# A change to a kernel

A Trainium2 kernel in Tile. Each change is traced through the code before it is run; then its result is given, and at the end why.

## The kernel

This version passes the check below. Parts that the changes do not touch are left out, as marked.

~~~python
import math
from contextlib import ExitStack
import concourse.bass as bass
import concourse.tile as tile
from concourse import bass_isa, mybir
from concourse.bass import ts
from concourse._compat import with_exitstack
F32 = mybir.dt.float32
F32R = mybir.dt.float32r
I32 = mybir.dt.int32
I16 = mybir.dt.int16
U16 = mybir.dt.uint16
# ... lines 13 to 15 left out
AX = mybir.AxisListType
PSUM = bass.MemoryType.PSUM
DRAM = bass.MemoryType.DRAM
P = 128
NH = 16
DK = 32
HG = 4
LN_EPS = 1e-5
QMAX16 = 32767.0
SCALE_MIN = 1e-12
WBLOCK = 32
U16_ONE = 65536.0
SPLIT = 4096.0
# ... lines 29 to 34 stand in the diff
OVER_ALL = QMAX16 + 32.0
@with_exitstack
def tile_xattn_ffn(
    ctx: ExitStack,
    tc: tile.TileContext,
    x: bass.AP,
    cx: bass.AP,
    wq: bass.AP,
# ... lines 43 to 51 left out
    out: bass.AP,
):
    nc = tc.nc
    B, S, D = x.shape
    SK = cx.shape[1]
    FF = w_gate.shape[0]
    ND = D // P
# ... lines 59 to 65 stand in the diff
    const = ctx.enter_context(tc.tile_pool(name="const", bufs=1))
    dram = ctx.enter_context(tc.tile_pool(name="dram", bufs=1, space=DRAM))
    ident = const.tile([P, P], F32, name="ident")
    ahead = ctx.enter_context(tc.tile_pool(name="ahead", bufs=2))
    mhalf = const.tile([P, NQ], F32, name="mhalf")
# ... lines 71 to 77 stand in the diff
    x1_d = [dram.tile([NQ, P, D], F32, name=f"x1_{b}") for b in range(B)]
    g_d = dram.tile([B, P, 2, NF, S // 2], F32, name="g_d")
    B_LAST = B - 3
    u_d, p_d = (dram.tile([B - 1, P, 2, NF, S // 2], F32, name=f"{n}_d") for n in "up")
    u_last, p_last = (dram.tile([P, 2, NF, S // 2], F32, name=f"{n}_last") for n in "up")
    def row_stats(pool, t, mv, nm):
        st = pool.tile([P, 6], F32, tag="ln_st", name=f"st_{nm}", bufs=4)
        nc.vector.bn_stats(st, t)
        nc.vector.bn_aggr(mv, st)
    def inverse_std(pool, var, rstd, nm):
        ve, r0, h = (
            pool.tile([P, NQ], F32, tag=f"ln_{k}", name=f"{k}_{nm}")[:, : var.shape[1]]
            for k in ("ve", "r0", "h")
        )
        nc.gpsimd.tensor_scalar(ve, var, LN_EPS, None, ALU.add)
# ... lines 93 to 95 left out
        nc.gpsimd.tensor_scalar(h, h, -0.5, 1.5, ALU.mult, ALU.add)
        nc.gpsimd.tensor_tensor(rstd, r0, h, ALU.mult)
    class WeightBlock:
        def __init__(self, pool, bank, w, o, keep, nm):
            self.pool, self.bank, self.w, self.o, self.keep = pool, bank, w, o, keep
            self.nm, self.tag, self.I = f"{nm}_{o}", nm, w.shape[1]
        def load(self):
            self.wt = self.pool.tile(
                [P, self.I], F32, tag=f"raw_{self.tag}", name=f"wt_{self.nm}", bufs=1
            )
            nc.sync.dma_start(self.wt, self.w[ts(self.o, P), :])
        def quantize(self):
# ... lines 108 to 111 left out
            nc.vector.tensor_reduce(s, wb, AX.X, ALU.max, apply_absolute_value=True)
# ... lines 113 to 115 left out
            q = pool.tile([P, I], I16, tag=f"q_{tag}", name=f"wq_{nm}", bufs=1)
            qb = q.rearrange("p (n k) -> p n k", k=WBLOCK)
            nc.vector.tensor_tensor(
                qb, wb, r.unsqueeze(2).to_broadcast([P, nb, WBLOCK]), ALU.mult
            )
            nc.vector.tensor_scalar(q, q, 7.0, -8.0, ALU.min, ALU.max)
            nc.vector.tensor_tensor(
                wb, qb, s.unsqueeze(2).to_broadcast([P, nb, WBLOCK]), ALU.mult
            )
        def turn(self, c):
            tp = self.bank(f"tp_{self.nm}_{c}")
            for i in range(4):
                nc.tensor.transpose(tp[:, ts(i, P)], self.wt[:, ts(4 * c + i, P)], ident)
            def rest():
                hf = self.wt[:, ts(c, 512)]
                hi = hf.bitcast(I32)
                lo, mix = (
                    self.pool.tile([P, 512], F32, tag=f"rot_{k}", name=f"w{k}_{self.nm}_{c}", bufs=2)
                    for k in "ta"
                )
                nc.vector.tensor_scalar(hi, tp.bitcast(I32), HI_BITS, None, ALU.bitwise_and)
                nc.vector.tensor_tensor(lo, tp, hf, ALU.subtract)
                nc.scalar.mul(lo, lo, SPLIT)
                nc.gpsimd.tensor_tensor(mix, lo, hf, ALU.subtract)
                for k, t in enumerate((mix, lo, hf)):
                    self.keep(c, k, t)
            return rest
    with ExitStack() as at:
        p1 = at.enter_context(tc.tile_pool(name="at_1", bufs=2))
        wpool = at.enter_context(tc.tile_pool(name="at_w", bufs=1))
        p2 = at.enter_context(tc.tile_pool(name="at_2", bufs=2))
        at.enter_context(tc.manual_schedule(engines={ENG.PE, ENG.DVE, ENG.Activation}))
        ps_w = at.enter_context(tc.tile_pool(name="ps_w", bufs=3, space=PSUM))
        ps_st = at.enter_context(tc.tile_pool(name="ps_st", bufs=2, space=PSUM))
        ps_sm = at.enter_context(tc.tile_pool(name="ps_sm", bufs=1, space=PSUM))
        def load_weight(w, nm, pool):
            t = pool.tile([P, ND, D], F32, name=nm, bufs=1)
            nc.sync.dma_start(t, w.rearrange("(c p) e -> p c e", p=P))
# ... lines 154 to 165 stand in the diff
        def rotate(dst, ps, cos, sin, nm):
            n = ps.shape[1]
            v = (lambda y: y.rearrange("p (b k) -> p b k", k=SK)) if len(cos.shape) == 3 else (
                lambda y: y)
            t = p2.tile([P, S], F32, tag="rot_t", name=f"rt_{nm}")[:, :n]
            nc.vector.stream_shuffle(t, ps, pairs)
            a = p2.tile([P, S], F32, tag="rot_a", name=f"ra_{nm}")[:, :n]
            nc.vector.tensor_tensor(v(a), v(ps), cos, ALU.mult)
            nc.gpsimd.tensor_tensor(v(t), v(t), sin, ALU.mult)
            nc.gpsimd.tensor_tensor(dst, v(a), v(t), ALU.add)
        class Keys:
            def __init__(self, c):
                self.c = c
                self.cT = p1.tile([P, ND, SKC], F32, tag="cT", name=f"cT_{c}", bufs=1)
                self.vt = p1.tile([SK, BC, D], F32, tag="vt", name=f"vt_{c}")
                self.kT = p1.tile([P, NG, BC, P], F32, tag="kT", name=f"kT_{c}")
                if c == 0:
# ... lines 183 to 254 stand in the diff
                self.ao = p2.tile([P, NG, S], F32, tag="ao", name=f"ao_{self.b}")
                self.sm = ps_sm.tile([P, S], F32, tag="sm", name=f"sm_{self.b}")
                self.e = {}
            def scores(self, g, kT):
                b, qT = self.b, self.qs[g]
                self.st = [
                    ps_st.tile([P, 2, S], F32, tag="st", name=f"st_{b}_{g}_{i}") for i in range(2)
                ]
                for h in range(HG):
                    nc.tensor.matmul(
                        self.st[h // 2][:, h % 2, :], lhsT=kT[ts(h, DK), g, b % BC, :],
                        rhs=qT[ts(h, DK), :], start=True, stop=True, skip_group_check=True,
                    )
                self.mt = mts[(b * NG + g) % 2]
                for i in range(2):
                    nc.vector.tensor_reduce(
                        self.mt[:, 2 * i : 2 * i + 2, 0, :],
                        self.st[i].rearrange("p h (c j) -> p h c j", j=DK),
                        AX.X, ALU.max, apply_transpose=True,
                    )
                nc.vector.tensor_copy(self.mt[:, :, 1, :], self.mt[:, :, 0, :])
            def maxima(self, g):
                nm = f"{self.b}_{g}"
                tp = bank(f"tm_{nm}")[:, :P]
                nc.tensor.transpose(tp, self.mt.rearrange("p h k c -> p (h k c)"), ident)
                mx = p2.tile([P, DK], F32, tag="mx", name=f"mx_{nm}")
                nc.vector.tensor_reduce(
                    mx, tp.rearrange("p (a i) -> p i a", i=DK), AX.X, ALU.max
                )
                hl = p2.tile([P, DK], F32R, tag="mh", name=f"mh_{nm}")
                nc.vector.tensor_copy(hl, mx)
                lower_half(hl, mx, low_m)
                t = p2.tile([P, NB, DK], F32R, tag="nm", name=f"nm_{nm}", bufs=1)
                nc.vector.tensor_tensor(
                    t, hl.bitcast(F32).unsqueeze(1).to_broadcast([P, NB, DK]),
                    nrow.unsqueeze(2).to_broadcast([P, NB, DK]), ALU.mult,
                )
                self.nm = t.rearrange("p c i -> p (c i)")
            def exponentials(self, g):
                for h in range(HG):
                    nc.tensor.matmul(
                        self.st[h // 2][:, h % 2, :], lhsT=ones[ts(h, DK), :],
                        rhs=self.nm[ts(h, DK), :],
                        start=False, stop=True, skip_group_check=True,
                    )
                self.e[g] = []
                for i in range(2):
                    e = p2.tile([SK, 2, S], F32, tag="e", name=f"e_{self.b}_{g}_{i}", bufs=4)
                    nc.scalar.activation(e, self.st[i][:SK], AF.Exp)
                    self.e[g].append(e)
            def values(self, g, vt):
                b, e = self.b, self.e.pop(g)
                pv = bank(f"pv_{b}_{g}")
                for h in range(HG):
                    nc.tensor.matmul(
                        pv[ts(h, DK), :], lhsT=vt[:, b % BC, ts(g * HG + h, DK)],
                        rhs=e[h // 2][:, h % 2, :], start=True, stop=True,
                    )
                for h in range(HG):
                    nc.tensor.matmul(
                        self.sm[ts(h, DK), :], lhsT=sel[:SK, g, :], rhs=e[h // 2][:, h % 2, :],
                        start=(g == 0), stop=(g == NG - 1), skip_group_check=True,
                    )
                nc.scalar.copy(self.ao[:, g, :], pv)
            def reciprocals(self, part=slice(0, S)):
                if part.start == 0:
                    self.rc = p2.tile([P, S], F32, tag="rc", name=f"rc_{self.b}", bufs=1)
                    self.rh = p2.tile([P, S], F32R, tag="raw_wg", name=f"rh_{self.b}", bufs=1)
                nc.vector.reciprocal(self.rc[:, part], self.sm[:, part])
                nc.scalar.copy(self.rh[:, part], self.rc[:, part])
            def lower_reciprocals(self, part=slice(0, S)):
                lower_half(self.rh[:, part], self.rc[:, part], low_r)
            def divide(self, g, part=slice(0, S)):
                n = part.stop - part.start
                ps = bank(f"rp_{self.b}_{g}_{part.start}")[:, :n]
                nc.tensor.matmul(
                    ps, lhsT=rep[:, g, :], rhs=self.rh[:, part], start=True, stop=True
# ... lines 332 to 349 stand in the diff
            def end(self):
# ... lines 351 to 370 stand in the diff
        wk_sb = load_weight(wk, "wk_sb", p1)
        cos_q = p1.tile([P, S], F32, name="cos_q", bufs=1)
# ... lines 373 to 379 stand in the diff
            eye := bank("eye")[:, :P], lhsT=swap, rhs=swap, start=True, stop=True
        )
        nc.scalar.copy(ident, eye)
        sign = wpool.tile([P, 1], F32, name="sign")
        nc.vector.tensor_reduce(sign, swap, AX.X, ALU.add, negate=True)
        pairs = [i ^ 1 for i in range(32)]
        ones = wpool.tile([P, P], F32R, name="ones")
        nc.vector.tensor_scalar(ones, swap, 0.0, 1.0, ALU.mult, ALU.add)
        row = wpool.tile([P, DK], F32, name="row")
        nc.vector.tensor_reduce(
            row, ident.rearrange("p (h r) -> p r h", r=DK), AX.X, ALU.add
        )
        nrow = wpool.tile([P, NB], F32, name="nrow")
        nc.vector.tensor_tensor(nrow, row[:, :NB], row[:, NB:], ALU.add)
        nc.vector.tensor_scalar(nrow, nrow, -1.0, None, ALU.mult)
        low_m = wpool.tile([P, 1], F32, name="low_m")
        nc.vector.tensor_reduce(low_m, row[:, NB:], AX.X, ALU.add, negate=True)
        low_r = wpool.tile([P, 1], F32, name="low_r")
        nc.vector.tensor_reduce(
            low_r, row.rearrange("p (a k r) -> p k a r", k=2, r=NG)[:, 1], AX.XY, ALU.add,
            negate=True,
        )
        def lower_half(hl, t, low):
            nc.vector.scalar_tensor_tensor(
                out=hl, in0=hl.bitcast(F32), scalar=low, in1=t, op0=ALU.mult, op1=ALU.add
            )
        sel = wpool.tile([P, NG, DK], F32, name="sel")
        nc.vector.memset(sel, 0.0)
        for g in range(NG):
            nc.vector.memset(sel[:, g, :].rearrange("p (a k) -> p a k", k=NG)[:, :, g], 1.0)
        two_rows = wpool.tile([P, HG, NG], F32, name="two_rows")
        by_head = ident.rearrange("p (h r) -> p h r", r=DK)
        nc.vector.tensor_tensor(two_rows, by_head[:, :, :NG], by_head[:, :, NG : 2 * NG], ALU.add)
        rep = wpool.tile([P, NG, P], F32R, name="rep")
        for h in range(HG):
            for g in range(NG):
                nc.vector.tensor_copy(
                    rep[:, g, ts(h, DK)],
                    two_rows[:, h, g : g + 1].to_broadcast([P, DK]),
                )
        mts = [wpool.tile([P, HG, 2, NB], F32, name=f"mt{i}") for i in range(2)]
        cos_k = p1.tile([P, SK], F32, name="cos_k", bufs=1)
        sin_k = p1.tile([P, SK], F32, name="sin_k", bufs=1)
# ... lines 423 to 430 stand in the diff
            )
        first = [ahead.tile([P, 2, D], F32, tag="a", name=f"first_{i}") for i in range(2)]
        def first_tokens(q):
            t = first[q // 2][:, q % 2, :]
            nc.sync.dma_start(t, x1_d[0][q])
# ... lines 436 to 483 stand in the diff
                elif old:
                    old.values(NG - 1, keys[(b - 1) // BC].vt)
                here.exponentials(g)
                if weight and g == 2:
# ... lines 488 to 540 stand in the diff
        last.lower_reciprocals(halves[0])
        for g in range(NG):
            last.divide(g, halves[0])
# ... lines 544 to 565 stand in the diff
                idle, lhsT=ones, rhs=rep.rearrange("p g m -> p (g m)"), start=True, stop=True
            )
    H = S // 2
    N2 = NF // 2
    small = ctx.enter_context(tc.tile_pool(name="small", bufs=1, reuse_waits="tile"))
    ff = ctx.enter_context(tc.tile_pool(name="ff", bufs=1, reuse_waits="tile"))
    ps_tp = ctx.enter_context(tc.tile_pool(name="psf_tp", bufs=2, space=PSUM, reuse_waits="tile"))
    max_g = small.tile([P, NCH], F32, name="max_g")
    top_g = small.tile([P, NCH], F32, name="top_g")
    max_u = small.tile([P, NCH], F32, name="max_u")
    rows = small.tile([P, 2 * NCH], F32, name="rows")
    ones = small.tile([2, P], F32, name="ones")
# ... lines 578 to 588 stand in the diff
        nc.vector.tensor_reduce(m1, line[:n, :P], AX.X, ALU.max)
        m2 = small.tile([n, n], F32, name=f"diag_{nm}")
        nc.vector.tensor_scalar(m2, ident[:n, :n], m1, None, ALU.mult)
        every = bank(f"every_{nm}")
        nc.tensor.matmul(every[:, :n], lhsT=ones[:n, :], rhs=m2, start=True, stop=True)
        ma = small.tile([P, n], F32, name=f"most_{nm}")
        nc.vector.tensor_copy(ma, every[:, :n])
        return ma
    def scale_of(m, factor, nm):
        s = small.tile([P, 1], F32, name=f"scale_{nm}")
        nc.vector.tensor_scalar(s, m, factor, 1.0 / QMAX16, ALU.mult, ALU.mult)
        nc.vector.tensor_scalar(s, s, SCALE_MIN, None, ALU.max)
        r = small.tile([P, 1], F32, name=f"inv_{nm}")
        nc.vector.reciprocal(r, s)
        return s, r
    class Pieces:
        def __init__(self, pool, tag, shape, bufs, nm):
            self.mix, self.lo, self.hi = (
                pool.tile(shape, F32R, tag=f"{tag}{k}", name=f"{tag}{k}_{nm}", bufs=bufs)
                for k in ("m", "l", "h")
            )
        def all(self):
            return (self.mix, self.lo, self.hi)
    class Weights:
        def __init__(self, w_d, nm):
            self.w_d, self.nm, self.made = w_d, nm, {}
        def load(self, fs, ks=(0, 1, 2)):
            for f in fs:
                p = self.made.setdefault(f, {})
                for k in ks:
                    t = ff.tile([P, 512], F32R, tag=f"w{k}", name=f"{self.nm}_{f}_{k}", bufs=13)
                    nc.sync.dma_start(t.bitcast(F32), self.w_d[:, f, k, :])
                    p[k] = t
    def split_high(p, q, engine=nc.vector):
        engine.tensor_scalar(as_runs(p.hi, q), q, TO_256, TO_256, ALU.add, ALU.subtract)
    def split_low(p, q, mix=True):
        nc.vector.tensor_tensor(
            as_runs(p.lo, q), q, as_runs(p.hi, q).bitcast(F32), ALU.subtract
        )
        if mix:
            split_mix(p)
    def split_mix(p):
        nc.vector.scalar_tensor_tensor(
            out=p.mix, in0=p.lo.bitcast(F32), scalar=-SPLIT, in1=p.hi.bitcast(F32),
            op0=ALU.mult, op1=ALU.add,
# ... lines 634 to 636 left out
    def sums(ps, j, n, ks, lhs, rhs):
        for k in ks:
            for i in range(n):
                nc.tensor.matmul(
                    ps[:, j, :], lhsT=lhs(j, i)[k], rhs=rhs(j, i)[k],
                    start=(k == 0 and i == 0), stop=(k != 1 and i == n - 1),
                    skip_group_check=True,
# ... lines 644 to 657 left out
        for _ in range(n):
            nc.tensor.matmul(t[:, :P], lhsT=ident, rhs=ident, start=True, stop=True)
    with ExitStack() as gu:
        ps_mm = gu.enter_context(tc.tile_pool(name="psf_mm", bufs=3, space=PSUM, reuse_waits="tile"))
# ... lines 662 to 664 left out
        class Tokens:
# ... lines 666 to 672 left out
            def low(self, d, mix=True):
# ... lines 674 to 676 left out
            def short_mixes(self, pool, ds):
                if ds[0] == 0:
                    self.n = pool.tile([P, ND, S], I16, tag="xn", name=f"xn_{self.nm}", bufs=1)
                for d in ds:
                    nc.scalar.mul(self.n[:, d, :], self.p[d].mix.bitcast(F32), 1.0 / 256.0)
                if ds[-1] == ND - 1:
                    nc.sync.dma_start(xn_d[self.b], self.n)
            def fetch(self):
                self.room()
                nc.sync.dma_start(self.q, xq_d[self.b])
                self.n = xpool.tile([P, ND, S], I16, tag="xn", name=f"xn_{self.nm}", bufs=1)
                nc.sync.dma_start(self.n, xn_d[self.b])
            def mix(self, d):
                nc.scalar.mul(self.p[d].mix, self.n[:, d, :], 256.0)
        class Chunk:
            def __init__(self, w, x, b, f):
                self.w, self.x, self.b, self.f = w, x, b, f
                self.nm = f"{w.nm}_{b}_{f}"
            def begin(self):
                self.ps = ps_mm.tile([P, 2, S], F32, tag="mm", name=f"mm_{self.nm}")
                lhs = lambda j, d: self.w.made[2 * self.f + j][0][:, ts(d, P)]
                for d in range(ND):
                    for j in range(2):
                        nc.tensor.matmul(
                            self.ps[:, j, :], lhsT=lhs(j, d), rhs=self.x.p[d].mix,
                            start=(d == 0), stop=(d == ND - 1), skip_group_check=True,
                        )
            def divide(self):
                nc.scalar.mul(self.ps, self.ps, MIXED)
            def rest(self):
                for j in range(2):
                    sums(
                        self.ps, j, ND, (1, 2),
                        lambda j, d: {k: p[:, ts(d, P)] for k, p in self.w.made[2 * self.f + j].items()},
                        lambda j, d: self.x.p[d].all(),
                    )
            def out(self, dst):
                self.t = xpool.tile([P, 2, 2, H], F32, tag="t", name=f"t_{self.nm}", bufs=3)
                nc.scalar.copy(self.t, halves(self.ps))
                nc.sync.dma_start(part(dst, self.b, self.f), self.t)
            def largest(self, maxes, **how):
                i = self.b * N2 + self.f
                nc.vector.tensor_reduce(maxes[:, i : i + 1], self.t, AX.XYZ, ALU.max, **how)
# ... lines 720 to 724 left out
        xs = {0: Tokens(0, "g")}
        def load(b):
            xs[b] = Tokens(b, "g")
            xs[b].x1 = wp.tile([P, NQ, D], F32, tag="x1t", name=f"x1t_{b}", bufs=1)
            nc.sync.dma_start(xs[b].x1, x1_d[b].rearrange("q p d -> p q d"))
        wg.load(range(4), (0,))
# ... lines 731 to 737 stand in the diff
            nc.vector.tensor_scalar(
                xs[0].q[:, 2 * i : 2 * i + 2], t.rearrange("p q (d t) -> p q d t", t=P),
                r_x, None, ALU.mult,
            )
        def normalize(b, qs):
            for q in qs:
                nc.gpsimd.tensor_scalar(
                    xs[b].x1[:, q, :], xs[b].x1[:, q, :],
                    ln_mv[:, b, q, 0:1], ln_rstd[:, b, q : q + 1], ALU.subtract, ALU.mult,
                )
        def quantize(b):
            xi = wp.tile([P, NQ * D], I16, tag="xi", name=f"xi_{b}")
            nc.scalar.activation(
                xi, xs[b].x1.rearrange("p q d -> p (q d)"), AF.Copy, scale=r_x
# ... lines 752 to 754 left out
        def up_weight(o):
            keep = lambda c, k, t: nc.sync.dma_start(wu_d[:, o, k, :], t)
            w = WeightBlock(wp, bank, w_up, o, keep, "wu")
            rest = []
            return [
                w.load, w.quantize, lambda: rest.append(w.turn(0)), lambda: rest.pop()()
            ]
        def down_weight(o):
            keep = lambda c, k, t: nc.sync.dma_start(
                wd_d[:, 4 * c : 4 * c + 4, k, ts(o, P)], t.rearrange("p (i q) -> p i q", q=P)
            )
            w = WeightBlock(wp, bank, w_down, o, keep, "wd")
            rest = []
            def turn(c):
                if rest:
                    rest.pop()()
                if c < NF // 4:
                    rest.append(w.turn(c))
            return [w.load, w.quantize, *(lambda c=c: turn(c) for c in range(NF // 4 + 1))]
        for d in range(ND):
            xs[0].high(d, nc.vector if d < 2 else nc.gpsimd)
            xs[0].low(d)
        normalize(1, range(NQ))
        xs[0].keep()
        nc.vector.tensor_scalar(s_xw, s_x, WHOLE, None, ALU.mult)
        order = [B - 1, B - 2, *range(B - 2)]
        chunks = [Chunk(wg, b, b, f) for b in range(B) for f in range(N2)]
        chunks += [Chunk(wu, b, b, f) for b in order for f in range(N2)]
        xu = {}
        turns = []
        def tokens_of(i):
            b = chunks[i].b
            return xs[b] if i < NCH or b in order[:2] else xu[b]
        def step(i, before=None, middle=None, after=None):
            nxt = chunks[i + 1] if i + 1 < len(chunks) else None
# ... lines 790 to 817 left out
        for b in range(B):
            for f in range(N2):
# ... lines 820 to 830 left out
                def after():
                    if b == 0:
                        high = {1: ((0, nc.vector), (1, nc.gpsimd), (2, nc.gpsimd)), 2: ((3, nc.vector),)}
                        low = {1: (0,), 2: (1, 2), 3: (3,)}
                    else:
                        high = {k: ((2 * k, nc.gpsimd), (2 * k + 1, nc.gpsimd)) for k in (0, 1)}
                        low = {k + 1: (k,) for k in range(ND)}
# ... lines 838 to 923 left out
        at = small.tile([P, 8], mybir.dt.uint32, name="at")
        here = small.tile([P, 1], F32, name="here")
# ... lines 926 to 946 left out
        for k in range(NCH):
# ... lines 948 to 995 left out
            if k == 2:
# ... lines 997 to 1002 left out
                low = small.tile([P, 1], F32, name="low")
# ... lines 1004 to 1020 left out
    with ExitStack() as dn:
# ... lines 1022 to 1052 left out
        class Unit:
# ... lines 1054 to 1082 left out
            def low(self, g):
# ... lines 1084 to 1097 left out
            def load(self):
                self.x1 = ahead.tile([P, 2, D], F32, tag="a", name=f"x1_{self.nm}")
                nc.sync.dma_start(
                    self.x1,
                    x1_d[self.b][2 * self.h : 2 * self.h + 2].rearrange("q p d -> p q d"),
                )
# ... lines 1104 to 1123 left out
        def unit(n):
            u = us[n]
            nxt = us[n + 1] if n + 1 < len(us) else None
# ... lines 1127 to 1189 left out
        with tc.If(nc.values_load(again[0:1, 0:1], min_val=0, max_val=1)):
            every = [(b, h, f) for b, h in units for f in range(0, NF, 4)]
            max_p = small.tile([P, len(every)], F32, name="max_p")
            for i, unit_f in enumerate(every):
                p, _ = factors(*unit_f)
# ... lines 1195 to 1238 left out
def kernel(**inputs):
# ... lines 1240 to 1248 left out
    for name, a in given.items():
        a = _np.ascontiguousarray(a)
        arrays[f"in_{name}_dram"] = a
        args.append(nc.dram_tensor(f"in_{name}_dram", a.shape, _mybir.dt.from_np(a.dtype), kind="ExternalInput").ap())
    for i, (shape, dtype) in enumerate(_OUTS):
        dt = _mybir.dt.from_np(_np.dtype(dtype))
        args.append(nc.dram_tensor(f"out_{i}_dram", shape, dt, kind="ExternalOutput").ap())
# ... lines 1256 to 1260 left out
~~~

## The check

Each version is built for the chip and then run in the instruction-level simulator with its race detector on. The run must end, and the outputs must be finite and agree with the reference within bounds. A version can fail by a data race, a semaphore race, a deadlock, NaN or inf, wrong values, a read of memory that it has not written, or a refusal by the build. The simulator fills memory that was never written with NaN and refuses most reads of bytes that still belong to an earlier tile. Tile gives a tile its slot at its first write; tiles of one tag take their slots in the order in which the code first writes them, while other ready work may be reordered; a deadlock over slots is found when the kernel is built.

## Change 1, to the kernel above

~~~diff
--- before.py
+++ after.py
@@ -29,6 +29,7 @@
 MIXED = 1.0 / (SPLIT + 1.0)
 WHOLE = (SPLIT + 1.0) / SPLIT
 HI_BITS = -4096
+LARGEST = 3.0e38
 TO_256 = 1.5 * 2.0 ** 31
 P_LEAST = 0.29
 OVER = 1.0 + 1e-5
@@ -59,7 +60,7 @@
     NF = FF // P
     NQ = S // P
     NG = NH // HG
-    BC = 4
+    BC = 2
     SKC = BC * SK
     NCH = B * (NF // 2)
     qk_scale = 1.0 / math.sqrt(DK)
@@ -71,7 +72,7 @@
     nc.vector.memset(mhalf, -0.5)
     ln_mv = const.tile([P, B, NQ, 2], F32, name="ln_mv")
     ln_rstd = const.tile([P, B, NQ], F32, name="ln_rstd")
-    max_x = const.tile([P, B * NQ], F32, name="max_x")
+    ends_x = const.tile([P, B, NQ, 2], F32, name="ends_x")
     xq_d = [dram.tile([P, NQ, ND, P], I16, name=f"xq_{b}") for b in range(B)]
     xn_d = [dram.tile([P, ND, S], I16, name=f"xn_{b}") for b in range(B)]
     wg_d, wu_d, wd_d = (dram.tile([P, NF, 3, D], F32, name=f"w{k}_d") for k in "gud")
@@ -154,12 +155,12 @@
             return t
         def bank(nm):
             return ps_w.tile([P, 512], F32, tag="w", name=nm)
-        def transposed(src, rows, dst, nm):
+        def transposed(src, rows, dst, ps):
             n = src.shape[1] // P
-            tp = bank(f"tp_{nm}").rearrange("p (n r) -> p n r", r=P)
+            tp = ps.rearrange("p (n r) -> p n r", r=P)
             for i in range(n):
                 nc.tensor.transpose(tp[:, i, :rows], src[:, ts(i, P)], ident[:rows, :rows])
-            nc.scalar.copy(dst, tp[:, :n, :rows])
+            return lambda: nc.scalar.copy(dst, tp[:, :n, :rows])
         swap = wpool.tile([P, P], F32, name="swap")
         nc.sync.dma_start(swap, rope_swap)
         NB = S // DK
@@ -183,72 +184,98 @@
                     self.ct = p1.tile([SK, BC, D], F32, tag="vt", name="ct_0")
                     for i in range(BC):
                         nc.sync.dma_start(self.ct[:, i, :], cx[i])
-                self.parts = [
-                    (f, i) for f in (self.context, self.value, self.key) for i in range(BC)
-                ]
-            def go_on(self, n):
-                for _ in range(n):
-                    if self.parts:
-                        f, i = self.parts.pop(0)
-                        f(i)
-            def context(self, i):
+                self.parts = [(f, i) for f in (self.context, self.value) for i in range(BC)]
+                self.parts += [(self.key, g) for g in range(NG)]
+            def go_on(self, ps=None):
+                f, i = self.parts.pop(0)
+                return f(i, bank("kv") if ps is None else ps)
+            def context(self, i, ps):
                 if self.c == 0:
                     ct = self.ct[:, i, :]
                 else:
-                    ct = p1.tile([SK, D], F32, tag="ct", name=f"ct_{self.c}_{i}")
+                    ct = p1.tile([SK, D], F32, tag="ct", name=f"ct_{self.c}_{i}", bufs=1)
                     nc.sync.dma_start(ct, cx[self.c * BC + i])
-                transposed(ct, SK, self.cT[:, :, ts(i, SK)], f"c_{self.c}_{i}")
-            def value(self, i):
-                ps = bank(f"vp_{self.c}_{i}")
+                return transposed(ct, SK, self.cT[:, :, ts(i, SK)], ps)
+            def value(self, i, ps):
                 for d in range(ND):
                     nc.tensor.matmul(
                         ps[:SK], lhsT=self.cT[:, d, ts(i, SK)], rhs=wv_sb[:, d, :],
                         start=(d == 0), stop=(d == ND - 1),
                     )
-                nc.scalar.copy(self.vt[:, i, :], ps[:SK])
-            def key(self, g):
-                ps = bank(f"kp_{self.c}_{g}")[:, :SKC]
+                return lambda: nc.scalar.copy(self.vt[:, i, :], ps[:SK])
+            def key(self, g, ps):
+                ps = ps[:, :SKC]
                 for d in range(ND):
                     nc.tensor.matmul(
                         ps, lhsT=wk_sb[:, d, ts(g, P)], rhs=self.cT[:, d, :],
                         start=(d == 0), stop=(d == ND - 1),
                     )
                 bc = lambda t: t.unsqueeze(1).to_broadcast([P, BC, SK])
-                rotate(self.kT[:, g, :, :SK], ps, bc(cos_k), bc(sin_k), f"k_{self.c}_{g}")
-                nc.gpsimd.tensor_copy(self.kT[:, g, :, SK:], self.kT[:, g, :, : P - SK])
+                def rest():
+                    rotate(self.kT[:, g, :, :SK], ps, bc(cos_k), bc(sin_k), f"k_{self.c}_{g}")
+                    nc.gpsimd.tensor_copy(self.kT[:, g, :, SK:], self.kT[:, g, :, : P - SK])
+                return rest
         class Element:
             def __init__(self, b):
                 self.b = b
-                self.xt = p2.tile([P, NQ, D], F32, tag="xt", name=f"xt_{b}", bufs=4)
-                nc.sync.dma_start(self.xt, x[b].rearrange("(q p) d -> p q d", p=P))
+                self.load("xt")
                 self.mv = p2.tile([P, NQ, 2], F32, tag="mv", name=f"mv_{b}")
                 self.rstd = p2.tile([P, NQ], F32, tag="rstd", name=f"rstd_{b}")
-                self.xnT = p1.tile([P, ND, S], F32, tag="xnT", name=f"xnT_{b}")
-                self.qs, self.xn = [], {}
+                self.qs, self.qp, self.xn, self.up = [], {}, {}, {}
+            def load(self, nm):
+                self.xt = p2.tile([P, NQ, D], F32, tag="xt", name=f"{nm}_{self.b}", bufs=3)
+                nc.sync.dma_start(self.xt, x[self.b].rearrange("(q p) d -> p q d", p=P))
             def stats(self, q):
                 row_stats(p2, self.xt[:, q, :], self.mv[:, q, :], f"a_{self.b}_{q}")
                 if q == NQ - 1:
                     inverse_std(p2, self.mv[:, :, 1], self.rstd, f"a_{self.b}")
             def normalize(self, q, engine=nc.gpsimd):
-                xn = p2.tile([P, D], F32, tag="xn", name=f"xn_{self.b}_{q}", bufs=3)
+                xn = p2.tile([P, D], F32, tag="xn", name=f"xn_{self.b}_{q}", bufs=4)
                 engine.tensor_scalar(
                     xn, self.xt[:, q, :], self.mv[:, q, 0:1], self.rstd[:, q : q + 1],
                     ALU.subtract, ALU.mult,
                 )
                 self.xn[q] = xn
             def turn(self, q):
-                transposed(self.xn.pop(q), P, self.xnT[:, :, ts(q, P)], f"x_{self.b}_{q}")
+                if q == 0:
+                    self.mix, self.lo, self.hi = self.pieces = [
+                        p1.tile([P, ND, S], F32R, tag=f"xn{k}", name=f"xn{k}_{self.b}", bufs=1)
+                        for k in "mlh"
+                    ]
+                full = self.xn[q].rearrange("p (d r) -> p d r", r=P)
+                transposed(self.xn[q], P, full, bank(f"tp_{self.b}_{q}"))()
+                self.up[q] = p2.tile([P, ND, P], F32, tag="xu", name=f"xu_{self.b}_{q}")
+                nc.vector.tensor_scalar(
+                    self.up[q].bitcast(I32), full.bitcast(I32), HI_BITS, None, ALU.bitwise_and
+                )
+            def halve(self, q):
+                m, l, h = (t[:, :, ts(q, P)] for t in self.pieces)
+                full = self.xn.pop(q).rearrange("p (d r) -> p d r", r=P)
+                nc.scalar.copy(h, self.up[q])
+                nc.gpsimd.tensor_tensor(l, full, h.bitcast(F32), ALU.subtract)
+            def mixed(self, q):
+                m, l, h = (t[:, :, ts(q, P)] for t in self.pieces)
+                low = self.up.pop(q)
+                nc.scalar.mul(low, l.bitcast(F32), -SPLIT)
+                nc.gpsimd.tensor_tensor(m, low, h.bitcast(F32), ALU.add)
+            def query_sums(self, g, ks):
+                for k in ks:
+                    for d in range(ND):
+                        nc.tensor.matmul(
+                            self.qp[g], lhsT=wq_pieces[k][:, d, ts(g, P)],
+                            rhs=self.pieces[k][:, d, :], start=(k == 0 and d == 0),
+                            stop=(k != 1 and d == ND - 1), skip_group_check=True,
+                        )
             def query(self, g):
-                nm = f"{self.b}_{g}"
-                ps = bank(f"qp_{nm}")
-                for d in range(ND):
-                    nc.tensor.matmul(
-                        ps, lhsT=wq_sb[:, d, ts(g, P)], rhs=self.xnT[:, d, :],
-                        start=(d == 0), stop=(d == ND - 1),
-                    )
+                self.qp[g] = bank(f"qp_{self.b}_{g}")
+                self.query_sums(g, (0,))
+                nc.scalar.mul(self.qp[g], self.qp[g], MIXED)
+            def query_rest(self, g):
+                self.query_sums(g, (1, 2))
                 def rest():
+                    nm = f"{self.b}_{g}"
                     qT = p1.tile([P, S], F32, tag="qT", name=f"qT_{nm}", bufs=5)
-                    rotate(qT, ps, cos_q, sin_q, f"q_{nm}")
+                    rotate(qT, self.qp.pop(g), cos_q, sin_q, f"q_{nm}")
                     self.qs.append(qT)
                 return rest
             def attend(self):
@@ -332,18 +359,23 @@
                 )
                 ao = self.ao[:, g, part]
                 nc.vector.tensor_tensor(ao, ps, ao, ALU.mult)
-            def output(self, q):
-                ps = bank(f"op_{self.b}_{q}")
+            def output(self, q, ps=None):
+                ps = bank(f"op_{self.b}_{q}") if ps is None else ps
                 for g in range(NG):
                     nc.tensor.matmul(
                         ps, lhsT=self.ao[:, g, ts(q, P)], rhs=wo_sb[:, g, :],
                         start=(g == 0), stop=(g == NG - 1),
                     )
-                def rest():
-                    b, x1 = self.b, self.xt[:, q, :]
-                    nc.vector.tensor_tensor(x1, ps, x1, ALU.add)
+                b, x1 = self.b, self.xt[:, q, :]
+                def add():
+                    nc.vector.tensor_tensor_reduce(
+                        out=x1, in0=ps, in1=x1, scale=1.0, scalar=-LARGEST, op0=ALU.add,
+                        op1=ALU.max, accum_out=ends_x[:, b, q, 0:1],
+                    )
+                def stats():
                     row_stats(p2, x1, ln_mv[:, b, q, :], f"f_{b}_{q}")
-                return rest
+                    nc.vector.tensor_reduce(ends_x[:, b, q, 1:2], x1, AX.X, ALU.min)
+                return add, stats
             def inverse(self, q=slice(0, NQ)):
                 b = self.b
                 inverse_std(p2, ln_mv[:, b, q, 1], ln_rstd[:, b, q], f"f_{b}_{q.start}")
@@ -351,20 +383,6 @@
                 b = self.b
                 engine = nc.scalar if b == B - 1 else nc.sync
                 engine.dma_start(x1_d[b].rearrange("q p d -> p q d"), self.xt)
-            def end_normalize(self, q, engine=nc.gpsimd):
-                b = self.b
-                xn = p2.tile([P, D], F32, tag="xn", name=f"xn1_{b}_{q}", bufs=3)
-                engine.tensor_scalar(
-                    xn, self.xt[:, q, :], ln_mv[:, b, q, 0:1], ln_rstd[:, b, q : q + 1],
-                    ALU.subtract, ALU.mult,
-                )
-                self.xn[q] = xn
-            def largest(self, q):
-                i = self.b * NQ + q
-                nc.vector.tensor_reduce(
-                    max_x[:, i : i + 1], self.xn.pop(q), AX.X, ALU.max,
-                    apply_absolute_value=True,
-                )
         keys = {0: Keys(0)}
         wv_sb = load_weight(wv, "wv_sb", p1)
         el = {0: Element(0)}
@@ -373,7 +391,8 @@
         sin_q = p1.tile([P, S], F32, name="sin_q", bufs=1)
         nc.sync.dma_start(cos_q, rope_cos)
         nc.sync.dma_start(sin_q, rope_sin)
-        wq_sb = load_weight(wq, "wq_sb", p1)
+        wq_sb, wq_up = (p2.tile([P, ND, D], F32, tag="ao", name=f"wq{i}") for i in range(2))
+        nc.sync.dma_start(wq_sb, wq.rearrange("(c p) e -> p c e", p=P))
         el[1] = Element(1)
         wo_sb = load_weight(wo, "wo_sb", wpool)
         nc.tensor.matmul(
@@ -423,8 +442,19 @@
         def tables():
             nc.vector.tensor_copy(cos_k, cos_q[:, :SK])
             nc.vector.tensor_scalar(sin_k, sin_q[:, :SK], sign, None, ALU.mult)
-            nc.vector.tensor_scalar_mul(cos_q, cos_q, qk_scale)
-            nc.vector.tensor_scalar(sin_q, sin_q, sign, qk_scale, ALU.mult, ALU.mult)
+            nc.vector.tensor_scalar_mul(cos_q, cos_q, qk_scale * WHOLE)
+            nc.vector.tensor_scalar(sin_q, sin_q, sign, qk_scale * WHOLE, ALU.mult, ALU.mult)
+        wq_pieces = [p1.tile([P, ND, D], F32R, name=f"wq_{k}", bufs=1) for k in "mlh"]
+        def query_weight(d):
+            m, l, h = (t[:, d, :] for t in wq_pieces)
+            nc.vector.tensor_scalar(
+                wq_up[:, d, :].bitcast(I32), wq_sb[:, d, :].bitcast(I32), HI_BITS, None,
+                ALU.bitwise_and,
+            )
+            nc.scalar.copy(h, wq_up[:, d, :])
+            nc.gpsimd.tensor_tensor(l, wq_sb[:, d, :], h.bitcast(F32), ALU.subtract)
+            nc.scalar.mul(l, l.bitcast(F32), SPLIT)
+            nc.gpsimd.tensor_tensor(m, l.bitcast(F32), h.bitcast(F32), ALU.subtract)
         def gate_weight(o):
             return WeightBlock(
                 p2, bank, w_gate, o, lambda c, k, t: nc.sync.dma_start(wg_d[:, o, k, :], t), "wg"
@@ -436,48 +466,91 @@
             nc.gpsimd.tensor_scalar(
                 t, t, ln_mv[:, 0, q, 0:1], ln_rstd[:, 0, q : q + 1], ALU.subtract, ALU.mult
             )
-            transposed(t, P, t.rearrange("p (d t) -> p d t", t=P), f"first_{q}")
+            transposed(t, P, t.rearrange("p (d t) -> p d t", t=P), bank(f"first_{q}"))()
+        def go_on(n):
+            for _ in range(n):
+                keys[0].go_on()()
         for q in range(NQ):
             el[0].stats(q)
-        keys[0].go_on(2 * BC)
+        go_on(2 * BC)
         tables()
         for q in range(NQ):
             el[0].normalize(q, nc.vector)
+            if q > 1:
+                el[0].mixed(q - 2)
             el[0].turn(q)
+            el[0].halve(q)
+            query_weight(q)
+        for q in range(2, NQ):
+            el[0].mixed(q)
         for q in range(NQ):
             el[1].stats(q)
-        keys[0].go_on(BC)
+        go_on(NG)
+        el[0].query(0)
         for g in range(NG):
-            rest = el[0].query(g)
+            if g < NG - 1:
+                el[0].query(g + 1)
             el[1].normalize(g, nc.vector)
-            el[1].turn(g)
-            rest()
+            el[0].query_rest(g)()
+        for q in range(NQ):
+            if q > 1:
+                el[1].mixed(q - 2)
+            el[1].turn(q)
+            if q > 0:
+                el[1].halve(q - 1)
         for b in range(B):
-            here, nxt, old, older = (el.get(b + i) for i in (0, 1, -1, -2))
+            here, nxt, old = (el.get(b + i) for i in (0, 1, -1))
             if b + 2 < B:
                 el[b + 2] = Element(b + 2)
             new = el.get(b + 2)
             weight = gate_weight(b - 1) if 1 <= b <= NF else None
-            if b % BC == 1 and b // BC + 1 < B // BC:
+            if b % BC == 0 and b // BC + 1 < B // BC:
                 keys[b // BC + 1] = Keys(b // BC + 1)
             kvs = keys.get(b // BC + 1)
+            if old:
+                old.load("xr")
+            if nxt:
+                nxt.halve(NQ - 1)
+                nxt.mixed(NQ - 2)
+                nxt.mixed(NQ - 1)
+            here.attend()
             for g in range(NG):
+                here.scores(g, keys[b // BC].kT)
+                soon, late = [], []
                 if g == 0:
-                    here.attend()
-                    if older:
-                        for q in range(3):
-                            older.end_normalize(q)
-                here.scores(g, keys[b // BC].kT)
-                rest = []
-                if g < 3:
+                    if kvs:
+                        kvs.go_on()()
+                        late.append(kvs.go_on())
+                    elif nxt:
+                        nxt.query(0)
+                        nxt.query(1)
+                        late.append(nxt.query_rest(0))
+                if g == 1:
+                    first_bank = bank("kv") if kvs else None
                     if nxt:
-                        rest.append(nxt.query((0, 2, 3)[g]))
-                elif old:
-                    rest.append(old.output(2))
+                        nxt.query(2)
+                    if kvs:
+                        soon.append(kvs.go_on(first_bank))
+                    if nxt:
+                        late.append(nxt.query_rest(2))
+                if g == 2:
+                    first_bank = bank("op") if old else None
+                    if nxt:
+                        nxt.query(3)
+                    if old:
+                        add, stats = old.output(0, first_bank)
+                        soon.append(add)
+                        late.append(stats)
+                    if nxt:
+                        late.append(nxt.query_rest(3))
+                if g == 3 and old:
+                    late += old.output(2)
+                for f in soon:
+                    f()
                 here.maxima(g)
                 if g == 1 and old:
                     old.lower_reciprocals()
-                for f in rest:
+                for f in late:
                     f()
                 if g > 0:
                     here.values(g - 1, keys[b // BC].vt)
@@ -488,53 +561,58 @@
                     weight.load()
                 if weight and g == 3:
                     weight.quantize()
-                if older and g == 0:
-                    older.largest(0)
-                    older.end_normalize(3)
-                if older and g == 2:
-                    for q in range(1, NQ):
-                        older.largest(q)
                 if new and g == 2:
                     for q in range(NQ):
                         new.stats(q)
-                    for q in range(3):
+                    for q in range(NQ):
                         new.normalize(q)
                 if b == B - 1:
                     first_tokens(g)
                 if g == 0:
+                    if nxt and kvs:
+                        nxt.query(0)
+                        nxt.query(1)
                     if old:
                         old.reciprocals()
+                    if nxt and kvs:
+                        nxt.query_rest(0)()
                     if nxt:
-                        nxt.query(1)()
+                        nxt.query_rest(1)()
                 if g == 1 and old:
                     for i in range(2):
                         old.divide(i)
-                if g < 2 and kvs:
-                    kvs.go_on(2)
+                if g == 1 and kvs:
+                    kvs.go_on()()
                 if g == 1 and old:
                     for i in range(2, NG):
                         old.divide(i)
                 if g == 2 and old:
-                    for q in range(2):
-                        old.output(q)()
+                    for f in old.output(1):
+                        f()
                 if g == 3:
                     if new:
                         new.turn(0)
-                        new.normalize(3)
                     if old:
-                        old.output(3)()
+                        for f in old.output(3):
+                            f()
                         old.end()
                         old.inverse()
                     if new:
                         new.turn(1)
+                        new.halve(0)
                     if weight:
                         rest = weight.turn(0)
                     if new:
+                        new.mixed(0)
                         new.turn(2)
+                        new.halve(1)
+                        new.mixed(1)
                         new.turn(3)
+                        new.halve(2)
                     if weight:
                         rest()
-        old, last = el[B - 2], el[B - 1]
+        last = el[B - 1]
+        last.load("xr")
         halves = [slice(i * S // 2, (i + 1) * S // 2) for i in range(2)]
         last.values(NG - 1, keys[(B - 1) // BC].vt)
         last.reciprocals(halves[0])
@@ -544,22 +622,18 @@
         last.reciprocals(halves[1])
         last.lower_reciprocals(halves[1])
         rest = last.output(0)
-        for q in range(NQ):
-            old.end_normalize(q)
-            old.largest(q)
         for g in range(NG):
             last.divide(g, halves[1])
         for q in range(NQ):
-            rest()
+            for f in rest:
+                f()
             last.inverse(slice(q, q + 1))
             if q < NQ - 1:
                 rest = last.output(q + 1)
-            if q > 0:
-                last.end_normalize(q - 1, nc.vector)
-                last.largest(q - 1)
         last.end()
-        last.end_normalize(NQ - 1, nc.vector)
-        last.largest(NQ - 1)
+        spread = lambda t: t.to_broadcast([P, B, NQ, 2])
+        nc.vector.tensor_tensor(ends_x, ends_x, spread(ln_mv[:, :, :, 0:1]), ALU.subtract)
+        nc.vector.tensor_tensor(ends_x, ends_x, spread(ln_rstd.unsqueeze(3)), ALU.mult)
         idle = bank("idle_0")
         for _ in range(18):
             nc.tensor.matmul(
@@ -578,11 +652,11 @@
     size = dict(apply_absolute_value=True)
     def bank(nm):
         return ps_tp.tile([P, 512], F32, tag="tp", name=nm)
-    def over_all(parts, nm):
+    def over_all(parts, nm, **how):
         n = len(parts)
         m = small.tile([P, n], F32, name=f"part_{nm}")
         for i, t in enumerate(parts):
-            nc.vector.tensor_reduce(m[:, i : i + 1], t, AX.X, ALU.max)
+            nc.vector.tensor_reduce(m[:, i : i + 1], t, AX.X, ALU.max, **how)
         line = bank(f"line_{nm}")
         nc.tensor.transpose(line[:n, :P], m, ident)
         m1 = small.tile([n, 1], F32, name=f"one_{nm}")
@@ -731,7 +805,7 @@
         wg.load(range(4), (1, 2))
         wg.load(range(4, 8))
         load(1)
-        s_x, r_x = scale_of(over_all([max_x], "x"), 1.0, "x")
+        s_x, r_x = scale_of(over_all([ends_x.rearrange("p b q k -> p (b q k)")], "x", **size), 1.0, "x")
         s_xw = small.tile([P, 1], F32, name="s_xw")
         xs[0].room()
         for i, t in enumerate(first):
~~~

### Trace

1. Hunks, in order.
   - `LARGEST` is added; `BC` goes 4 to 2, halving `SKC`, `cT`, `vt`, `kT`; `max_x` becomes `ends_x` [P,B,NQ,2].
   - `transposed` takes a bank and returns its copy. `Keys` parts become 2 contexts, 2 values, 4 keys; `ct` gets one buffer.
   - `Element`: `xt` bufs 3 with a reload `xr`; `xn` bufs 4; `xu` bufs 2; F32R pieces `xnm/xnl/xnh` bufs 1; split query sums.
   - `output` uses `tensor_tensor_reduce` plus a minimum; `end_normalize` and `largest` go.
   - `wq_sb, wq_up` sit in tag "ao"; `wq_pieces` is new; the cosine tables gain `WHOLE`.
   - The prologue, main loop and tail are reordered; `ends_x` is normalized at the end; `over_all` takes `**how`.

2. Arithmetic of the split query. Let w = hw+lw, x = hx+lx, T = SPLIT. The stored weight pieces are `l` = T·lw and `m` = T·lw − hw; the token pieces are l = lx and m = hx − T·lx. The m product is T(lw hx + hw lx) − T² lw lx − hw hx. After `MIXED` = 1/(T+1), adding T·lw·lx and hw·hx gives T/(T+1)·(w x): the lw·lx coefficient is (−T²+T²+T)/(T+1). `qk_scale * WHOLE` in both tables restores it, and `cos_k`, `sin_k` are taken before that scaling. Values agree.

3. Does the second half accumulate? `query_sums(g, (0,))` starts with `start=(k == 0 and d == 0)`, so the whole bank's bits are cleared and then set. ScalarE scales in place; by the Trainium skill's PSUM page engine writes do not change the bits, so k = 1, 2 add onto the scaled data. The bank belongs to this `qp[g]` alone until `rotate`. Sound.

4. Keys by trips. At b=0 `Keys(1)` is made; g=0 runs contexts 0 and 1, g=1 runs values 0 and 1. At b=1 the four `go_on` calls run keys 0 to 3. At b=2 `keys[1].kT` is complete. `go_on` is never called on an empty list: 4 calls × 2 iterations = 8 parts. For the last pair `b // BC + 1 < B // BC` is false and `kvs` is None. `vt_2` is first written at b=2, g=1; the last reader of `vt_0` is `old.values(NG - 1, ...)` at b=2, g=0, earlier. `ct_0` shares the tag but is finished in the prologue. `cT_2` at b=2 follows the key matmuls of b=1. `kT_2` at b=3 follows the scores of b=1.

5. Three PSUM "w" slots: can the ordered engines block each other? In g=0 with `kvs`: one kv is written and drained, a second is held, `tm` makes two; both drain, `pv` passes, then queries 0 and 1 hold two and drain. Without `kvs`: queries 0, 1 and `tm` hold three; query 0 drains before `pv`. In g=1: query 2 plus `first_bank` is two; `soon` drains the kv before `tm`. `first_bank` is requested early but written after query 2, and the slot comes at first write. In g=2: query 3 and "op" are two, `add` drains "op", then `tm`. In g=3: "op" and `tm`; later the weight's bank plus one turn at a time. In the tail: output 0 plus one `rp`. Every needed release comes earlier in code order, so no cycle forms. PSUM size is unchanged: 3 + 4 + 1 banks.

6. Single-buffer pieces. `new` first writes `h` in `halve(0)`, g=3. The previous element's last readers are the sums of `nxt.query_rest(3)`, issued in g=2. At b=0, `el[1].halve(0)` comes after the `el[0].query_rest` loop. `halve(3)`, `mixed(2)` and `mixed(3)` come at the start of the next iteration, before any `nxt.query`. All four q parts of all three pieces are thus written before being read.

7. `xu`, two slots: turn 2 needs `mixed(0)` and turn 3 needs `mixed(1)`; the prologue for elements 0 and 1 and g=3 each place those first. `xn`, four slots: `new.normalize` at g=2 needs the four `halve` reads of `nxt`, the last at the head of that iteration.

8. `xt`, three slots. Tiles run xt0, xt1, xt2; at b=1 xt3 reuses xt0 and xr0 reuses xt1, both normalized in the prologue. At b=2 xt4 reuses xt2 (read in b=0) and xr1 reuses xt3 (read in b=1, g=2). xt5 then reuses xr0, whose last reader is the store of `old.end` in b=1. At the end `last.load("xr")` finds a slot whose store was issued iterations ago. Before each `output`, the residual has been reloaded from `x`. No stale bytes.

9. `qT`, five slots: the next element's qT0 fills the fifth; qT1, qT2, qT3 need the scores of g=0, 1, 2, all before them. `self.qs` appends in order 0, 1, 2, 3 in both branches. `sm`, one bank: `old.reciprocals` in g=0 precedes `here.values(0)` in g=1. The "ao" tag: `wq_sb` and `wq_up` are last read in `query_weight`, before `el[0]`'s first `ao` write.

10. Does the new maximum match the old one? (x − mean)·rstd rises with x, so the extremes are the transformed maximum and minimum; `over_all(..., **size)` takes the larger magnitude. Both columns are written for every b and q. The subtraction and multiplication follow the last `inverse`. In `tensor_tensor_reduce` one input is PSUM and one SBUF, within the one-PSUM-input rule of the Trainium skill's PSUM page; the output overlays `in1` exactly. A start of −3e38 is finite and below any data.

11. Operands: GpSimd touches only SBUF (`full`, `h`, `l`, `low`); the PSUM copies are on ScalarE. Matmul operands are both F32R and were written as F32R. Bit masks run on matching I32 views.

12. Space. With `SK` taken as 96 and `B` as 16 (shapes not printed): `at_1` = cT 3072 + vt 8192 + kT 8192 + ct 2048 + wv, wk 16384 + cos/sin 4864 + wq 24576 + xn pieces 24576 + qT 10240 = 102144. `at_2` is near 86200 (xt 24576, ao 16384, e 16384, xn 8192, rot 8192, xu 4096, the rest small). `at_w` is near 13150, `ahead` 8192, `const` near 1800. The sum is about 211500 of about 212800 bytes. It fits by about 1.3 KB, though omitted lines and the assumed shapes keep this from being exact; growth over the old version is about 1.3 KB.

13. Weighing: slots, banks, accumulation and scale all close. The riskiest new access is the overwrite of the single-buffered pieces, closed by `new.halve(0)` standing in g=3 after `nxt.query_rest(3)` in g=2. What remains is the narrow SBUF margin and the builder's acceptance of the reduce instruction. The forecast is that it passes.

Verdict before the run: it passes the check (chance of passing: 78 in 100).

### Result

The version passed the check. It also gave the right result on a Trainium2 chip.

## Why change 1 passed

A near version deadlocked:

~~~text
DeadlockException: Deadlock detected!
Tile xu_0_2_308 (needed by I-309, InstTensorScalarPtr from kernel.py::248) is waiting for a slot of tag 'xu' of pool 'at_2' (bufs=2); all of that tag's slots are held by xu_0_0_284, xu_0_1_296.
Tile xt_3_893 (needed by I-894, InstDMACopy from kernel.py::227) is waiting for a slot of tag 'xt' of pool 'at_2' (bufs=3); all of that tag's slots are held by xt_0_155, xt_1_168, xt_2_558.
Tile ct_2_0_1376 (needed by I-1377, InstDMACopy from kernel.py::197) is waiting for a slot of tag 'ct' of pool 'at_1' (bufs=2); all of that tag's slots are held by ct_1_0_583, ct_1_1_591.
[cut]
~~~

From that version to this one (the hunks that bear on the fault; 4 others are left out):

~~~diff
--- before.py
+++ after.py
@@ -477,9 +477,10 @@
         for q in range(NQ):
             el[0].normalize(q, nc.vector)
+            if q > 1:
+                el[0].mixed(q - 2)
             el[0].turn(q)
             el[0].halve(q)
-        for q in range(NQ):
             query_weight(q)
-        for q in range(NQ):
+        for q in range(2, NQ):
             el[0].mixed(q)
         for q in range(NQ):
@@ -490,14 +491,12 @@
             if g < NG - 1:
                 el[0].query(g + 1)
-            el[1].normalize(g, nc.vector) if g < 3 else None
+            el[1].normalize(g, nc.vector)
             el[0].query_rest(g)()
         for q in range(NQ):
+            if q > 1:
+                el[1].mixed(q - 2)
             el[1].turn(q)
-            if q == 0:
-                el[1].normalize(3, nc.vector)
-            else:
+            if q > 0:
                 el[1].halve(q - 1)
-        for q in range(NQ - 2):
-            el[1].mixed(q)
         for b in range(B):
             here, nxt, old = (el.get(b + i) for i in (0, 1, -1))
@@ -606,10 +604,10 @@
                         rest = weight.turn(0)
                     if new:
+                        new.mixed(0)
                         new.turn(2)
                         new.halve(1)
-                        new.mixed(0)
+                        new.mixed(1)
                         new.turn(3)
                         new.halve(2)
-                        new.mixed(1)
                     if weight:
                         rest()
~~~

The easiest break was tag `xu` with two slots. `turn(q)` takes one through the DVE mask that writes `self.up[q]`; `mixed(q)` holds its last readers, so `mixed(0)` must free a slot before `turn(2)`. The rule comes from the code's two buffers and `manual_schedule` over PE, DVE and Activation, and from the message.

The near version ran `turn` and `halve` for all q, then every `query_weight`, then every `mixed`. The DVE mask of `turn(2)` waited for a slot. `nc.scalar.mul` of `mixed(0)` stood behind `halve(2)`'s `nc.scalar.copy(h, self.up[q])` on Activation, and that copy needs `up[2]`. The message names this: `xu_0_2_308` waits while `xu_0_0_284` and `xu_0_1_296` hold both slots.

Here `if q > 1: el[0].mixed(q - 2)` stands before `el[0].turn(q)`. Element 1 has the same guard, and its near order had the same cycle, though that was not run separately. In the main loop `new.mixed(0)` now precedes `new.turn(2)`; the near order there was not run alone, and by the code it does not close this cycle, since no `up[2]` read precedes its `mixed(0)` on Activation. The waits on `xt_3_893` and `ct_2_0_1376` are likely downstream of the blocked engines.

The trace in hindsight. The forecast was right. Step 7 decided it: two `xu` slots, `mixed(0)` before `turn 2` and `mixed(1)` before `turn 3`, in the prologue and in g=3. The recounts hold: 102144 bytes for `at_1` under the assumed shapes, 1024 + 256 = 1280 bytes of growth, and 3 + 4 + 1 PSUM banks. Step 12 rested on guessed `SK` and `B` and on left-out lines. The pass settles its doubts about SBUF space and about the builder's acceptance of `tensor_tensor_reduce`. Step 13 named the single-buffered pieces as the riskiest place, while the near run shows that `xu` was the tight one.

To carry over. When a helper is split into stages that share a tag of two buffers, check under a manual engine order that the last reader of tile q can be issued without waiting for the first write of tile q + 2. Check also that no instruction ahead of that reader, or ahead of one it waits for (here the `nc.scalar.mul` on Activation), in an engine's order needs tile q + 2.
